# A change to a kernel

A Trainium2 kernel in raw Bass. Each change is traced through the code before it is run; then its result is given, and at the end why.

## The inputs

From the reference program:

~~~python
kernel_name = 'mk_prb_d1_jaxref_r8_a4b6ab'
~~~

The reference program's inputs, by name, type and shape:

~~~text
L0_attn_hidden_states: float32 [4, 256, 256]
L0_attn_w_qkv: float32 [256, 8192]
L0_attn_w_z: float32 [256, 4096]
L0_attn_w_b: float32 [256, 32]
L0_attn_w_a: float32 [256, 32]
L0_attn_w_out: float32 [4096, 256]
L0_attn_conv_w: float32 [8192, 4]
L0_attn_dt_bias: float32 [32]
L0_attn_A_log: float32 [32]
L0_attn_norm_weight: float32 [128]
L0_ffn_router_w: float32 [256, 8]
L0_ffn_w1: float32 [8, 256, 1024]
L0_ffn_w2: float32 [8, 512, 256]
L0_ffn_w_gate: float32 [256, 1024]
L0_ffn_w_up: float32 [256, 1024]
L0_ffn_w_down: float32 [1024, 256]
~~~

## The kernel

This version passes the check below. Parts that the changes do not touch are left out, as marked.

~~~python
from contextlib import ExitStack
import concourse.bass as bass
from concourse import mybir
F32 = mybir.dt.float32
F32R = mybir.dt.float32r
I32 = mybir.dt.int32
U32 = mybir.dt.uint32
ALU = mybir.AluOpType
ACT = mybir.ActivationFunctionType
P = 128
B, S, D = 4, 256, 256
T = B * S
NT = T // P
KD = D // P
HK, HV = 16, 32
REP = HV // HK
E, F = 8, 512
ES = 1024 // F
EA = E + ES
FJ = F // P
KS = 4
NBLK = 2 + 2 * REP
BH = B * REP
NM = BH * 2
C32, C64 = 32, 64
EC = 384
EPS_L2 = 1e-6
EPS_RMS = 1e-6
EPS_LN = 1e-5
LOG1P = 15
def at_least(eng, sem, per_group, group, count):
    value = group * per_group + count
    if isinstance(value, int) and value <= 0:
        return
    eng.wait_ge(sem, value)
def apart(eng, passed):
    eng.sem_inc(passed, 1)
def build(nc, x, w_heads, w_out, w_b, w_a, dt_bias, A_log, norm_w, router_w, w_up, w_down, out):
    n_dram = nc.dram_tensor("n_scratch", (4, 2, REP * B, C32, C32), F32).ap()
    r_dram = nc.dram_tensor("r_scratch", (4, 2 * REP * B, C32, C32), F32).ap()
    eg_dram = nc.dram_tensor("eg_scratch", (HK, REP * B * EC), F32).ap()
    with ExitStack() as ctx:
        def sb(name, shape, dt=F32, where=ctx):
            return where.enter_context(nc.sbuf_tensor(name, shape, dt))
        def sem(name, where=ctx):
            return where.enter_context(nc.semaphore(name))
# ... lines 47 to 55 left out
        nwneg = sb("nwneg", [P, 1])
        with ExitStack() as c1:
# ... lines 58 to 83 left out
            pT = [c1.enter_context(nc.psum_tensor(f"pT{i}", [P, 512], F32)) for i in range(4)]
            pL = c1.enter_context(nc.psum_tensor("pL", [P, NT, E + HV], F32))
            pA = [c1.enter_context(nc.psum_tensor(f"pA{i}", [HV, 512], F32)) for i in range(2)]
# ... lines 87 to 93 left out
            DVE_XN, ACT_STD = 2 * NT + 4, 1
            ACT_XT, ACT_XHI = ACT_STD + 4, ACT_STD + 8
            with nc.Block() as block:
                @block.sync
                def _(sp):
                    sp.dma_start(xn[:], x.rearrange("b (h p) d -> p (b h) d", p=P)).then_inc(x_in, 16)
                    sp.dma_start(acc[:], x.rearrange("b (h p) d -> p (b h) d", p=P)).then_inc(x_in, 16)
                    sp.dma_start(wrb[:, :, 0:E], router_w.rearrange("(k p) e -> p k e", p=P)).then_inc(small_in, 16)
                    sp.dma_start(wrb[:, :, E:], w_b.rearrange("(k p) e -> p k e", p=P)).then_inc(small_in, 16)
                    sp.dma_start(wa[:], w_a.rearrange("(k p) e -> p k e", p=P)).then_inc(small_in, 16)
                    sp.dma_start(dtb[:], dt_bias.rearrange("(h o) -> h o", o=1)).then_inc(small_in, 16)
                    sp.dma_start(alog[:], A_log.rearrange("(h o) -> h o", o=1)).then_inc(small_in, 16)
                    sp.dma_start(nw[:], norm_w.rearrange("(h o) -> h o", o=1)).then_inc(small_in, 16)
                    sp.wait_ge(eg_out, 1)
                    sp.dma_start(eg_dram.rearrange("g (r n) -> (g r) n", r=REP),
                                 egx[:].rearrange("h b n -> h (b n)")).then_inc(x_in, 16)
                    sp.wait_ge(x_in, 48)
                @block.gpsimd
                def _(gp):
                    gp.memset(ident[:], 0.0).then_inc(pool, 1)
                    gp.memset(start[:], 0.0).then_inc(pool, 1)
                    gp.memset(ones[:], 1.0).then_inc(pool, 1)
                    gp.memset(coef[:, E:EA, :], 1.0).then_inc(pool, 1)
                    gp.iota(iota_i[:], pattern=[[1, E]], base=0, channel_multiplier=0).then_inc(pool, 1)
                    gp.wait_ge(pool, 2)
                    for n, tile in enumerate((ident[:], start[:, 0:P], start[:, S:EC])):
                        gp.affine_select(out=tile, in_=tile, compare_op=ALU.not_equal, fill=1.0, base=0,
                                         pattern=[[-1, P]], channel_multiplier=1).then_inc(pool, 1)
                @block.vector
                def _(v):
# ... lines 124 to 146 left out
                    def step(ins):
                        done[0] += 1
                        ins.then_inc(dve, 1)
                        v.wait_ge(dve, done[0])
                    v.wait_ge(pe, 5)
                    v.wait_ge(pool, 8)
                    v.wait_ge(small_in, 96)
                    v.tensor_scalar(nwneg[:], nw[:], -1.0, None, ALU.mult).then_inc(dve, 1)
                    v.tensor_copy(iota_f[:], iota_i[:]).then_inc(dve, 1)
                    done[0] += 2
# ... lines 157 to 191 left out
                N_TOP = DVE_XN + 4 + 2 + 1 + 2 * NT + 2
                N_ABS = N_TOP + 2 + 2
                N_SP = N_ABS + 5 + (LOG1P - 3) // 2 + 4
                @block.scalar
                def _(a):
                    a.wait_ge(dve, 2 * NT + 1)
                    a.activation(rstd[:], rstd[:], ACT.Sqrt).then_inc(act, 1)
                    for n in range(4):
                        a.wait_ge(pe, n + 1)
                        a.copy(xT[:, n // 2, (n % 2) * 512:(n % 2 + 1) * 512], pT[n][:]).then_inc(act, 1)
                    for n in range(4):
                        a.copy(xhi[:, n // 2, (n % 2) * 512:(n % 2 + 1) * 512], pT[n][:]).then_inc(act, 1)
                    a.wait_ge(dve, N_TOP)
                    a.activation(s12[:, 0, :], gap[:], ACT.Sigmoid).then_inc(act, 1)
                    a.activation(s12[:, 1, :], gap[:], ACT.Sigmoid, scale=-1.0).then_inc(act, 1)
                    a.activation(beta[:].rearrange("p g t r -> p t g r"),
                                 pL[:, :, E:].rearrange("p t (g r) -> p t g r", r=REP),
                                 ACT.Sigmoid).then_inc(act, 1)
                    a.wait_ge(small_in, 96)
                    a.activation(nega[:], alog[:], ACT.Exp).then_inc(act, 1)
                    a.wait_ge(dve, N_ABS)
                    a.activation(u[:], u[:], ACT.Exp, scale=-1.0).then_inc(act, 1)
                    a.wait_ge(dve, N_SP)
                    ppv = pp[:].rearrange("h (b s) -> h b s", b=B)
                    a.activation(egx[:, :, 0:S], ppv, ACT.Exp, scale=nega[:]).then_inc(act, 1)
                    a.activation(egx[:, :, S:EC], ppv[:, :, P:S], ACT.Exp, scale=nega[:]).then_inc(act, 1)
                @block.tensor
                def _(te):
                    te.wait_ge(pool, 8)
                    te.wait_ge(dve, DVE_XN)
                    for n in range(4):
                        for t in range(4):
                            ins = te.transpose(pT[n][:, t * P:(t + 1) * P],
                                               xn[:, (n % 2) * 4 + t, (n // 2) * P:(n // 2 + 1) * P], ident[:])
                        ins.then_inc(pe, 1)
                    te.wait_ge(small_in, 96)
                    te.wait_ge(act, ACT_XT)
                    for t in range(NT):
                        for k in range(KD):
                            ins = te.matmul(pL[:, t, :], xT[:, k, t * P:(t + 1) * P], wrb[:, k, :],
                                            start=(k == 0), stop=(k == KD - 1))
                    ins.then_inc(pe, 1)
                    for n in range(2):
                        for k in range(KD):
                            ins = te.matmul(pA[n][:], wa[:, k, :], xT[:, k, n * 512:(n + 1) * 512],
                                            start=(k == 0), stop=(k == KD - 1))
                        ins.then_inc(pe, 1)
        with ExitStack() as c2:
# ... lines 240 to 250 left out
            pG = [c2.enter_context(nc.psum_tensor(f"pG{i}", [P, 512], F32)) for i in range(2)]
            pU = [c2.enter_context(nc.psum_tensor(f"pU{i}", [P, 512], F32)) for i in range(2)]
            pD = [c2.enter_context(nc.psum_tensor(f"pD{i}", [P, 2, D], F32)) for i in range(4)]
# ... lines 254 to 265 left out
            NH = 2 * FJ
            def hslot(j, par):
                return j if j else (0 if par == 0 else FJ)
            with nc.Block() as block:
                @block.sync
                def _(sp):
                    def load(e, par):
                        if not isinstance(e, int):
                            at_least(sp, w_hi, 2, e, -2)
                            apart(sp, passed)
                            at_least(sp, w_lo, 2, e, -2)
                            apart(sp, passed)
                        at_least(sp, w_in, 32, e, 0)
                        sp.dma_start(w1[par][:], w_up[bass.ds(e, 1)].rearrange("o p k f -> p (o k) f")).then_inc(w_in, 16)
                        sp.dma_start(w2[par][:], w_down[bass.ds(e, 1)].rearrange("o p k f -> p (o k) f")).then_inc(w_in, 16)
                    load(0, 0)
                    load(1, 1)
                    with sp.Fori(1, EA // 2) as m:
                        load(m * 2, 0)
                        load(m * 2 + 1, 1)
                @block.gpsimd
                def _(gp):
                    def split(e, par):
                        gp.wait_ge(w_in, e * 32 + 32)
                        at_least(gp, w_hi, 2, e, 2)
                        at_least(gp, down_full, 4, e, -4)
                        gp.tensor_tensor(w1lo[par][:], w1[par][:], w1hi[par][:].bitcast(F32), ALU.subtract).then_inc(w_lo, 1)
                        gp.tensor_tensor(w2lo[par][:], w2[par][:], w2hi[par][:].bitcast(F32), ALU.subtract).then_inc(w_lo, 1)
                    split(0, 0)
                    split(1, 1)
                    with gp.Fori(1, EA // 2) as m:
                        split(m * 2, 0)
                        split(m * 2 + 1, 1)
                @block.scalar
                def _(a):
                    def hi(e, par):
                        a.wait_ge(w_in, e * 32 + 32)
                        at_least(a, down_full, 4, e, -4)
                        a.copy(w1hi[par][:], w1[par][:]).then_inc(w_hi, 1)
                        a.copy(w2hi[par][:], w2[par][:]).then_inc(w_hi, 1)
                    def hidden(e, par, n):
                        j, half = n // 2, n % 2
                        a.wait_ge(gate_full, e * NH + n + 1)
                        at_least(a, hidden_made, NH, e, n - 1)
                        a.activation(sg[n % 2][:], pG[n % 2][:], ACT.Silu).then_inc(silu_made, 1)
                    def parts(e, par, n):
                        j, half = n // 2, n % 2
                        a.wait_ge(hidden_made, e * NH + n + 1)
                        at_least(a, down_full, 4, e, 0 if j else -4)
                        a.copy(hhi[:, hslot(j, par), half * 512:(half + 1) * 512], h32[n % 2][:]).then_inc(hhi_made, 1)
                    def expert(e, par, more):
                        for n in range(NH):
                            hidden(e, par, n)
                            if n:
                                parts(e, par, n - 1)
                            if n == 1 and more:
                                hi(e + 1, 1 - par)
                        parts(e, par, NH - 1)
                    hi(0, 0)
                    expert(0, 0, True)
                    expert(1, 1, True)
                    with a.Fori(1, EA // 2 - 1) as m:
                        expert(m * 2, 0, True)
                        expert(m * 2 + 1, 1, True)
                    expert(EA - 2, 0, True)
                    expert(EA - 1, 1, False)
                @block.vector
                def _(v):
                    def hidden(e, par, n):
                        v.wait_ge(up_full, e * NH + n + 1)
                        v.wait_ge(silu_made, e * NH + n + 1)
                        at_least(v, hhi_made, NH, e, n - 1)
                        at_least(v, hlo_made, NH, e, n - 1)
                        v.tensor_tensor(h32[n % 2][:], pU[n % 2][:], sg[n % 2][:], ALU.mult).then_inc(hidden_made, 1)
                    def parts(e, par, n):
                        j, half = n // 2, n % 2
                        v.wait_ge(hhi_made, e * NH + n + 1)
                        place = (slice(None), hslot(j, par), slice(half * 512, (half + 1) * 512))
                        v.tensor_tensor(hlo[place], h32[n % 2][:], hhi[place].bitcast(F32), ALU.subtract).then_inc(hlo_made, 1)
                    def add(e, par, n):
                        if n == 0:
                            at_least(v, down_added, NT, e, 0)
                            v.tensor_copy(cf[par][:], coef[:, bass.ds(e, 1), :].rearrange("p o t -> p (o t)")).then_inc(cf_made, 1)
                            v.wait_ge(cf_made, e + 1)
                        v.wait_ge(down_full, e * 4 + n + 1)
                        for i in range(2):
                            t = 2 * n + i
                            at_least(v, down_added, NT, e, t + 1 - NT)
                            v.scalar_tensor_tensor(out=acc[:, t, :], in0=pD[n][:, i, :], scalar=cf[par][:, t:t + 1],
                                                   in1=acc[:, t, :], op0=ALU.mult, op1=ALU.add).then_inc(down_added, 1)
                    def expert(e, par, before):
                        for n in range(NH):
                            if n == 2 and before:
                                for i in range(4):
                                    add(e - 1, 1 - par, i)
                            hidden(e, par, n)
                            if n:
                                parts(e, par, n - 1)
                        parts(e, par, NH - 1)
                    expert(0, 0, False)
                    expert(1, 1, True)
                    with v.Fori(1, EA // 2) as m:
                        expert(m * 2, 0, True)
                        expert(m * 2 + 1, 1, True)
                    for n in range(4):
                        add(EA - 1, 1, n)
                    v.wait_ge(down_added, EA * NT)
                @block.tensor
                def _(te):
                    def up(e, par, n):
                        j, half = n // 2, n % 2
                        if n == 0:
                            te.wait_ge(w_hi, e * 2 + 2)
                            te.wait_ge(w_lo, e * 2 + 2)
                        cols = slice(half * 512, (half + 1) * 512)
                        for bank, f0, full, read in ((pG, 0, gate_full, silu_made), (pU, F, up_full, hidden_made)):
                            at_least(te, read, NH, e, n - 1)
                            for k in range(KD):
                                w = (slice(None), k, slice(f0 + j * P, f0 + (j + 1) * P))
                                te.matmul(bank[n % 2][:], w1hi[par][w], xhi[:, k, cols], start=(k == 0), stop=False)
                                te.matmul(bank[n % 2][:], w1hi[par][w], xlo[:, k, cols], start=False, stop=False)
                                ins = te.matmul(bank[n % 2][:], w1lo[par][w], xhi[:, k, cols], start=False, stop=(k == KD - 1))
                            ins.then_inc(full, 1)
                    def down(e, par, n):
                        if n == 0:
                            te.wait_ge(hlo_made, e * NH + NH)
                        at_least(te, down_added, NT, e, 2 * n + 2 - NT)
                        for i in range(2):
                            t = 2 * n + i
                            for j in range(FJ):
                                h = (slice(None), hslot(j, par), slice(t * P, (t + 1) * P))
                                te.matmul(pD[n][:, i, :], hhi[h], w2hi[par][:, j, :], start=(j == 0), stop=False)
                                te.matmul(pD[n][:, i, :], hhi[h], w2lo[par][:, j, :], start=False, stop=False)
                                ins = te.matmul(pD[n][:, i, :], hlo[h], w2hi[par][:, j, :], start=False, stop=(j == FJ - 1))
                        ins.then_inc(down_full, 1)
                    def expert(e, par, before):
                        up(e, par, 0)
                        up(e, par, 1)
                        if before:
                            for n in range(4):
                                down(e - 1, 1 - par, n)
                        for n in range(2, NH):
                            up(e, par, n)
                    expert(0, 0, False)
                    expert(1, 1, True)
                    with te.Fori(1, EA // 2) as m:
                        expert(m * 2, 0, True)
                        expert(m * 2 + 1, 1, True)
                    for n in range(4):
                        down(EA - 1, 1, n)
        with ExitStack() as c3:
            wraw = sb("wraw", [P, KD * NBLK * P + (2 + REP) * KS], F32, c3)
            whi = [sb(f"whi{i}", [P, KD, NBLK * P], F32R, c3) for i in range(2)]
            wlo = [sb(f"wlo{i}", [P, KD, NBLK * P], F32R, c3) for i in range(2)]
            taps = [sb(f"taps{i}", [P, 2 + REP, KS], F32, c3) for i in range(2)]
            wo = [sb(f"wo{i}", [P, REP, D], F32, c3) for i in range(2)]
            eg = sb("eg", [P, REP, B, EC], F32, c3)
            conv = [sb(f"conv{i}", [P, 2, S], F32, c3) for i in range(2)]
            kq = sb("kq", [P, B, 2, S], F32, c3)
            vT = sb("vT", [P, REP, T], F32, c3)
            gated = vT
            sq = sb("sq", [P, BH, S], F32, c3)
            zs = sb("zs", [P, REP, T], F32, c3)
            vn = sb("vn", [P, NM, P], F32, c3)
            se = [sb(f"se{i}", [P, 2, NT], F32, c3) for i in range(2)]
            rk2 = sb("rk2", [P, NT], F32, c3)
            wneg = sb("wneg", [P, NT, REP], F32, c3)
            ssk = sb("ssk", [P, NT], F32, c3)
            half = sb("half", [P, NT], F32, c3)
            decay = [sb(f"decay{i}", [P, EC], F32, c3) for i in range(2)]
            nm = [sb(f"nm{i}", [P, BH, 2, EC], F32, c3) for i in range(2)]
            rb = sb("rb", [4 * NM, C32, C32], F32, c3)
            prod = sb("prod", [4 * NM, 256], F32, c3)
            rc = sb("rc", [P, NM, C32], F32, c3)
            rf = sb("rf", [P, NM, P], F32, c3)
            an = sb("an", [P, NM, P], F32, c3)
            zz = an
            t64 = sb("t64", [C64, NM, C64], F32, c3)
            tc2 = sb("tc2", [P, NM, C32], F32, c3)
            p1 = sb("p1", [P, NM, C32], F32, c3)
            p2 = sb("p2", [C64, NM, C64], F32, c3)
            epsq = sb("epsq", [P, NT], F32, c3)
            f2 = sb("f2", [P, NT, REP], F32, c3)
            fr = sb("fr", [P, NT, REP], F32, c3)
            pj = [c3.enter_context(nc.psum_tensor(f"pj{i}", [P, 2, S], F32)) for i in range(2)]
            pk1 = c3.enter_context(nc.psum_tensor("pk1", [P, 2, S], F32))
            pk2 = c3.enter_context(nc.psum_tensor("pk2", [P, 2, P], F32))
            ra = [c3.enter_context(nc.psum_tensor(f"ra{i}", [P, 512], F32)) for i in range(2)]
            rv = [c3.enter_context(nc.psum_tensor(f"rv{i}", [P, 512], F32)) for i in range(2)]
            head_w_in = sem("head_weights_in", c3)
            w_hi = sem("head_hi_made", c3)
            w_lo = sem("head_lo_made", c3)
            wo_in = sem("w_out_in", c3)
            eg_in = sem("decays_in", c3)
# ... lines 460 to 465 left out
            small = sem("key_scales", c3)
            sk_made = sem("key_norms_made", c3)
            kk_full = sem("kk_full", c3)
            decay_made = sem("decay_made", c3)
            nm_made = sem("nm_made", c3)
            blocks_out_sem = sem("blocks_out", c3)
            r_out = sem("inverse_blocks_out", c3)
            rb_in = sem("blocks_in", c3)
            elim = sem("elimination_step", c3)
            back_in = sem("inverse_blocks_in", c3)
            tt_made = sem("block_transposes_made", c3)
            a_full = sem("ra_full", c3)
            a_free = sem("ra_emptied", c3)
            v_full = sem("rv_full", c3)
            v_free = sem("rv_emptied", c3)
            o_sq = sem("output_squared", c3)
            f_step = sem("norm_factor_step", c3)
            f_root = sem("norm_factor_root", c3)
            acc_step = sem("acc_first_head", c3)
            init = sem("heads_init", c3)
            out_sem = sem("out_written", c3)
            NELIM = 2 * (C32 - 2) + 1
            ORDER = ("P0 TR0 TR1 P1 TR2 TR3 P2 P3 SQ LA1 W P4 LA2 K0 LB1_0 LB1_1 P5 K1 LB2_0 LB2_1 P6 K2 "
                     "U1_0 U1_1 P7 K3 N21_0 N21_1 VX U2_0 U2_1 VT0 VT1 VT2 VT3 O0 O1 O2 O3 P8 P9 SO P10 OUT0 OUT1 P11 "
                     "OUT2 OUT3 OUT4 OUT5 OUT6 OUT7").split()
            RING_A = {"TR": 4, "LA1": 1, "LB1": 2, "U1": 2, "U2": 2, "VT": 4}
            RING_V = {"SQ": 1, "LA2": 1, "LB2": 2, "N21": 2, "O": 4, "SO": 1, "OUT": 8}
            def kind(item):
                return item.split("_")[0] if "_" in item else (item if item in ("LA1", "LA2", "SQ", "SO", "W", "VX") else item.rstrip("0123456789"))
            FRONT = {"P", "SQ", "K", "VT", "VX"}
            AFIRST, VFIRST = RING_A["VT"], RING_V["SQ"]
            APER, VPER = sum(RING_A.values()), sum(RING_V.values())
            class Iteration:
                def __init__(self, b, odd, front=True, back=True, weights=True):
                    self.b, self.odd = b, odd
                    self.items = [i for i in ORDER if (weights if i == "W" else front if kind(i) in FRONT else back)]
                    self.abase = AFIRST + APER * b if back else 0
                    self.vbase = VFIRST + VPER * b if back else 0
                    aodd = (AFIRST + APER * odd) % 2 if back else 0
                    vodd = (VFIRST + VPER * odd) % 2 if back else 0
                    ring_a = [i for i in self.items if kind(i) in RING_A]
                    ring_v = [i for i in self.items if kind(i) in RING_V]
                    self.apos = {i: n for n, i in enumerate(ring_a)}
                    self.vpos = {i: n for n, i in enumerate(ring_v)}
                    self.abank = {i: ra[(aodd + n) % 2] for n, i in enumerate(ring_a)}
                    self.vbank = {i: rv[(vodd + n) % 2] for n, i in enumerate(ring_v)}
                def a(self, item):
                    return self.abase + self.apos[item] + 1
                def v(self, item):
                    return self.vbase + self.vpos[item] + 1
                def a_before(self, item):
                    if isinstance(self.b, int) and self.b <= 0:
                        return AFIRST if self.b == 0 and kind(item) in FRONT else 0
                    return AFIRST + APER * (self.b - 1) + FULL_A[item] + 1
                def v_before(self, item):
                    if isinstance(self.b, int) and self.b <= 0:
                        return VFIRST if self.b == 0 and kind(item) in FRONT else 0
                    return VFIRST + VPER * (self.b - 1) + FULL_V[item] + 1
            FULL_A = {i: n for n, i in enumerate([i for i in ORDER if kind(i) in RING_A])}
            FULL_V = {i: n for n, i in enumerate([i for i in ORDER if kind(i) in RING_V])}
            NG = HK
            def iterations(eng, run):
                run(Iteration(-1, 1, back=False))
                run(Iteration(0, 0))
                with eng.Fori(0, (NG - 4) // 2) as m:
                    run(Iteration(m * 2 + 1, 1))
                    run(Iteration(m * 2 + 2, 0))
                run(Iteration(NG - 3, 1))
                run(Iteration(NG - 2, 0, weights=False))
                run(Iteration(NG - 1, 1, front=False, weights=False))
            def number(item):
                return int(item.split("_")[1]) if "_" in item else int(item[len(kind(item)):])
            def col(half_):
                return slice(half_ * 512, (half_ + 1) * 512)
            block = c3.enter_context(nc.Block())
            @block.sync
            def _(sp):
                def load_weights(n):
                    at_least(sp, w_hi, 1, n, 0)
                    apart(sp, passed)
                    at_least(sp, w_lo, 2, n, 0)
                    sp.dma_start(wraw[:], w_heads[bass.ds(n, 1)].rearrange("o p f -> p (o f)")).then_inc(head_w_in, 16)
                def load_decays(n):
                    at_least(sp, decay_made, 2 * B, n, 0)
                    sp.dma_start(eg[:].rearrange("p r b s -> p (r b s)"),
                                 eg_dram[bass.ds(n, 1), :].rearrange("o n -> (o n)").partition_broadcast(P)).then_inc(eg_in, 16)
                def load_w_out(n, par):
                    if not isinstance(n, int) or n >= 2:
                        sp.wait_ge(v_free, VFIRST + VPER * (n - 1))
                        apart(sp, passed)
                    at_least(sp, wo_in, 16, n, 0)
                    sp.dma_start(wo[par][:], w_out[bass.ds(n, 1)].rearrange("o p r d -> p (o r) d")).then_inc(wo_in, 16)
                def blocks_out(n, par):
                    at_least(sp, nm_made, 16, n, 16)
                    for q in range(4):
                        for c in range(2):
                            sp.dma_start(n_dram[q, c].rearrange("m i c -> i m c"),
                                         nm[par][C32 * q:C32 * (q + 1), :, 0, S * c + C32 * q:S * c + C32 * (q + 1)]
                                         ).then_inc(blocks_out_sem, 16)
                    at_least(sp, blocks_out_sem, 128, n, 128)
                    apart(sp, passed)
                    at_least(sp, r_out, 16, n, 0)
                    sp.dma_start(rb[:], n_dram.rearrange("q h m i c -> (q h m) i c")).then_inc(rb_in, 16)
                def blocks_back(n, it):
                    sp.wait_ge(elim, NELIM * n + NELIM)
                    sp.dma_start(r_dram.rearrange("q m i c -> (q m) i c"), rb[:]).then_inc(r_out, 16)
                    sp.wait_ge(r_out, 16 * n + 16)
                    apart(sp, passed)
                    at_least(sp, a_full, 1, it.a_before("U2_1"), 0)
                    for q in range(4):
                        rows = slice(C32 * q, C32 * (q + 1))
                        src = r_dram[q].rearrange("m i c -> i m c")
                        sp.dma_start(rc[rows, :, :], src).then_inc(back_in, 16)
                        sp.dma_start(rf[rows, :, C32 * q:C32 * (q + 1)], src).then_inc(back_in, 16)
                sp.wait_ge(init, 4)
                load_weights(0)
                load_decays(0)
                load_w_out(0, 0)
                def run(it):
                    b = it.b
                    if "LA1" in it.items:
                        blocks_back(b, it)
                    if "W" in it.items:
                        load_weights(b + 2)
                    if "K3" in it.items:
                        blocks_out(b + 1, 1 - it.odd)
                        if "W" in it.items:
                            load_decays(b + 2)
                        if "LA1" in it.items:
                            load_w_out(b + 1, 1 - it.odd)
                    else:
                        out_v = out.rearrange("b (h p) d -> p (b h) d", p=P)
                        for t in range(0, NT, 4):
                            sp.wait_ge(v_free, it.v(f"OUT{t + 3}"))
                            sp.dma_start(out_v[:, t:t + 4, :], acc[:, t:t + 4, :]).then_inc(out_sem, 16)
                        sp.wait_ge(out_sem, 32)
                iterations(sp, run)
            @block.gpsimd
            def _(gp):
                def split_lo(n, par):
                    gp.wait_ge(head_w_in, 16 * n + 16)
                    at_least(gp, pj_full, 12, n, -12)
                    at_least(gp, conv_step, 24, n, -24)
                    apart(gp, passed)
                    gp.tensor_copy(taps[par][:], wraw[:, KD * NBLK * P:].rearrange("p (c k) -> p c k", k=KS)).then_inc(w_lo, 1)
                    gp.wait_ge(w_hi, n + 1)
                    gp.tensor_tensor(wlo[par][:], wraw[:, 0:KD * NBLK * P].rearrange("p (k f) -> p k f", k=KD),
                                     whi[par][:].bitcast(F32), ALU.subtract).then_inc(w_lo, 1)
                def key_norms(n, par, it):
                    gp.wait_ge(small, 3 * n + 1)
                    at_least(gp, a_free, 1, it.a_before("VT3"), 0)
                    gp.tensor_tensor(ssk[:], se[par][:, 0, :], half[:], ALU.pow).then_inc(sk_made, 1)
                def eliminate(n):
                    gp.wait_ge(rb_in, 16 * n + 16)
                    apart(gp, passed)
                    gp.memset(rb[:].rearrange("p i c -> p (i c)")[:, 0:C32 * C32:C32 + 1], 1.0).then_inc(elim, 1)
                    count = 1
                    for t in range(C32 - 2, 0, -1):
                        w = C32 - 1 - t
                        tmp = prod[:, 0:t * w].rearrange("p (i c) -> p i c", c=w)
                        gp.wait_ge(elim, n * NELIM + count)
                        gp.tensor_tensor(tmp, rb[:, 0:t, t:t + 1].to_broadcast([4 * NM, t, w]),
                                         rb[:, t:t + 1, t + 1:].to_broadcast([4 * NM, t, w]), ALU.mult).then_inc(elim, 1)
                        gp.wait_ge(elim, n * NELIM + count + 1)
                        gp.tensor_tensor(rb[:, 0:t, t + 1:], rb[:, 0:t, t + 1:], tmp, ALU.add).then_inc(elim, 1)
                        count += 2
                gp.memset(rf[:], 0.0).then_inc(init, 1)
                gp.memset(t64[:], 0.0).then_inc(init, 1)
                gp.memset(half[:], 0.5).then_inc(init, 1)
                gp.memset(prod[:], 0.0).then_inc(init, 1)
                gp.wait_ge(init, 4)
                split_lo(0, 0)
                def run(it):
                    for item in it.items:
                        if item == "W":
                            split_lo(it.b + 2, it.odd)
                        elif item == "SQ":
                            key_norms(it.b + 1, 1 - it.odd, it)
                        elif item == "K3":
                            eliminate(it.b + 1)
                iterations(gp, run)
            @block.scalar
            def _(a):
                def split_hi(n, par):
                    a.wait_ge(head_w_in, 16 * n + 16)
                    at_least(a, pj_full, 12, n, -12)
                    a.copy(whi[par][:], wraw[:, 0:KD * NBLK * P].rearrange("p (k f) -> p k f", k=KD)).then_inc(w_hi, 1)
                def tap(n, par, j):
                    a.wait_ge(pj_full, 12 * n + j + 1)
                    if j == 0:
                        a.wait_ge(w_lo, 2 * n + 1)
                    at_least(a, silu_made, 8, n, j - 1)
                    a.activation(conv[j % 2][:], pj[j % 2][:], ACT.Copy,
                                 scale=taps[par][:, j // 2, KS - 1:KS]).then_inc(tap_made, 1)
                def silu(n, it, j):
                    a.wait_ge(conv_step, 24 * n + 3 * (j + 1))
                    if j < 4:
                        at_least(a, kk_full, B, n, 0)
                        a.activation(kq[:, 2 * (j % 2):2 * (j % 2) + 2, j // 2, :], conv[j % 2][:], ACT.Silu).then_inc(silu_made, 1)
                    else:
                        at_least(a, v_full, 1, it.v_before("OUT7"), 0)
                        a.activation(vT[:, j // 2 - 2, col(j % 2)], conv[j % 2][:].rearrange("p b s -> p (b s)"),
                                     ACT.Silu).then_inc(silu_made, 1)
                def gate(n, it, j):
                    a.wait_ge(pj_full, 12 * n + j + 1)
                    if "O3" in it.items:
                        a.wait_ge(v_free, it.v("O3"))
                    a.activation(zs[:, (j - 8) // 2, col(j % 2)], pj[j % 2][:].rearrange("p b s -> p (b s)"),
                                 ACT.Silu).then_inc(z_made, 1)
                def run(it):
                    b, odd, items = it.b, it.odd, it.items
                    n, par = b + 1, 1 - odd
                    for item in items:
                        k = kind(item)
                        if item == "W":
                            split_hi(b + 2, odd)
                        elif k == "P":
                            j = number(item)
                            if j < 8:
                                tap(n, par, j)
                                if j not in (0, 4):
                                    silu(n, it, j - 1)
                            else:
                                gate(n, it, j)
                        elif item == "SQ":
                            silu(n, it, 3)
                            a.wait_ge(silu_made, 8 * n + 4)
                            at_least(a, v_full, 1, it.v_before("SO"), 0)
                            a.activation(sq[:].rearrange("p (b r) s -> p b r s", r=2), kq[:], ACT.Square).then_inc(sq_made, 1)
                        elif item == "VX":
                            silu(n, it, 7)
                        elif k == "TR":
                            i = number(item)
                            a.wait_ge(a_full, it.a(item))
                            a.copy(an[:, 4 * i:4 * i + 4, :].rearrange("p m t -> p (m t)"), it.abank[item][:]).then_inc(a_free, 1)
                        elif item == "LA1":
                            a.wait_ge(a_full, it.a(item))
                            bank = it.abank[item]
                            a.copy(p1[0:C32].rearrange("p m t -> p (m t)"), bank[0:C32, :])
                            a.copy(p1[C64:C64 + C32].rearrange("p m t -> p (m t)"), bank[C64:C64 + C32, :]).then_inc(a_free, 1)
                        elif k == "LB1":
                            i = number(item)
                            a.wait_ge(a_full, it.a(item))
                            a.copy(p2[:, 8 * i:8 * i + 8, :].rearrange("p m t -> p (m t)"), it.abank[item][0:C64, :]).then_inc(a_free, 1)
                        elif k in ("U1", "U2"):
                            i, c = number(item), int(k == "U2")
                            a.wait_ge(a_full, it.a(item))
                            a.copy(zz[:, c * BH + 4 * i:c * BH + 4 * i + 4, :], it.abank[item][:].rearrange("p (m t) -> p m t", t=P)).then_inc(a_free, 1)
                        elif k == "VT":
                            i = number(item)
                            a.wait_ge(a_full, it.a(item))
                            if i == 0:
                                a.wait_ge(sk_made, n + 1)
                            for r in range(REP):
                                for c in range(2):
                                    ins = a.activation(vn[:, c * BH + 2 * i + r, :], it.abank[item][:, (2 * r + c) * P:(2 * r + c + 1) * P],
                                                       ACT.Copy, scale=ssk[:, 2 * i + c:2 * i + c + 1])
                            ins.then_inc(a_free, 1)
                        elif k == "O":
                            i = number(item)
                            a.wait_ge(v_full, it.v(item))
                            a.activation(sq[:, 2 * i:2 * i + 2, :], it.vbank[item][:].rearrange("p (r s) -> p r s", r=2),
                                         ACT.Square).then_inc(o_sq, 1)
                        elif item == "SO":
                            a.wait_ge(v_free, it.v(item))
                            a.activation(fr[:], f2[:], ACT.Sqrt).then_inc(f_root, 1)
                split_hi(0, 0)
                iterations(a, run)
            @block.vector
            def _(v):
                def convolve(n, par, j):
                    v.wait_ge(tap_made, 8 * n + j + 1)
                    for s in range(1, KS):
                        if s > 1:
                            v.wait_ge(conv_step, 24 * n + 3 * j + s - 1)
                        y = conv[j % 2][:, :, s:S]
                        v.scalar_tensor_tensor(out=y, in0=pj[j % 2][:, :, 0:S - s],
                                               scalar=taps[par][:, j // 2, KS - 1 - s:KS - s], in1=y,
                                               op0=ALU.mult, op1=ALU.add).then_inc(conv_step, 1)
# ... lines 745 to 761 left out
                def run(it):
# ... lines 763 to 766 left out
                    for item in items:
# ... lines 768 to 770 left out
                        elif item == "SQ":
# ... lines 772 to 781 left out
                            v.wait_ge(small, 3 * n + 3)
                            v.tensor_scalar(se[par][:, 1, :], se[par][:, 1, :], EPS_RMS * P, None, ALU.mult).then_inc(v_free, 1)
                        elif k == "K":
                            decays(n, par, number(item))
                        elif item == "LA1":
                            v.wait_ge(back_in, 128 * b + 128)
                            v.transpose(t64[0:C32, :, 0:C32], rc[0:C32]).then_inc(tt_made, 1)
                            v.transpose(t64[C32:C64, :, C32:C64], rc[C32:C64]).then_inc(tt_made, 1)
                            v.transpose(tc2[C64:C64 + C32], rc[C64:C64 + C32]).then_inc(tt_made, 1)
                        elif item == "LA2":
                            v.wait_ge(v_full, it.v(item))
                            bank = it.vbank[item][:].rearrange("p (m t) -> p m t", t=C32)
                            v.tensor_copy(rf[0:C32, :, C32:C64], bank[0:C32])
                            v.tensor_copy(t64[C32:C64, :, 0:C32], bank[C32:C64])
                            v.tensor_copy(rf[C64:C64 + C32, :, C64 + C32:P], bank[C64:C64 + C32]).then_inc(v_free, 1)
                        elif k == "LB2":
                            i = number(item)
                            v.wait_ge(v_full, it.v(item))
                            v.tensor_copy(rf[0:C64, 8 * i:8 * i + 8, C64:P],
                                          it.vbank[item][0:C64].rearrange("p (m t) -> p m t", t=C64)).then_inc(v_free, 1)
                        elif k == "N21":
                            i = number(item)
                            v.wait_ge(v_full, it.v(item))
                            part = vn[:, BH + 4 * i:BH + 4 * i + 4, :]
                            v.tensor_tensor(part, it.vbank[item][:].rearrange("p (m t) -> p m t", t=P), part, ALU.add).then_inc(v_free, 1)
                        elif k == "O":
                            i = number(item)
                            if i == 0:
                                v.wait_ge(z_made, 4 * b + 4)
                                if "VT3" in items:
                                    v.wait_ge(a_full, it.a("VT3"))
                            v.wait_ge(o_sq, 4 * b + i + 1)
                            v.scalar_tensor_tensor(out=gated[:, :, i * S:(i + 1) * S],
                                                   in0=it.vbank[item][:].rearrange("p (r s) -> p r s", r=2),
                                                   scalar=nwneg[:, 0:1], in1=zs[:, :, i * S:(i + 1) * S],
                                                   op0=ALU.mult, op1=ALU.mult).then_inc(v_free, 1)
                        elif item == "SO":
                            v.wait_ge(v_full, it.v(item))
                            v.scalar_tensor_tensor(out=f2[:], in0=it.vbank[item][:, 0:NT * REP].rearrange("p (t r) -> p t r", r=REP),
                                                   scalar=1.0 / P, in1=se[odd][:, 1, :].unsqueeze(2).to_broadcast([P, NT, REP]),
                                                   op0=ALU.mult, op1=ALU.add).then_inc(v_free, 1)
                        elif k == "OUT":
                            t = number(item)
                            if t == 0:
# ... lines 826 to 833 left out
                            v.scalar_tensor_tensor(out=acc[:, t, :], in0=bank[:, D:2 * D], scalar=fr[:, t, 1:2], in1=acc[:, t, :],
                                                   op0=ALU.mult, op1=ALU.add).then_inc(v_free, 1)
                iterations(v, run)
            @block.tensor
            def _(te):
                def project(n, par, j):
                    if j == 0:
                        te.wait_ge(w_hi, n + 1)
                        te.wait_ge(w_lo, 2 * n + 2)
                    if j < 2:
                        at_least(te, z_made, 4, n, j - 1)
                    elif j < 10:
                        te.wait_ge(conv_step, 24 * n + 3 * (j - 1))
                    else:
                        te.wait_ge(z_made, 4 * n + j - 9)
                    bank, cols = pj[j % 2][:].rearrange("p b s -> p (b s)"), col(j % 2)
                    for k in range(KD):
                        w = (slice(None), k, slice(j // 2 * P, (j // 2 + 1) * P))
# ... lines 852 to 855 left out
                def fill_a(it, item, after=None):
                    place = it.apos[item] - 1 if after is None else max(it.apos[item] - 1, it.apos[after] + 1)
                    at_least(te, a_free, 1, it.abase, place)
                    return it.abank[item]
                def fill_v(it, item, after=None):
                    place = it.vpos[item] - 1 if after is None else max(it.vpos[item] - 1, it.vpos[after] + 1)
                    at_least(te, v_free, 1, it.vbase, place)
                    return it.vbank[item]
                def diagonal(par, m):
                    return nm[par][:, m % BH, 0, S * (m // BH):S * (m // BH) + P]
                def run(it):
                    b, odd, items = it.b, it.odd, it.items
                    n, par = b + 1, 1 - odd
                    for item in items:
# ... lines 870 to 913 left out
                        elif item == "LA2":
                            te.wait_ge(a_free, it.a("LA1"))
                            te.wait_ge(tt_made, 3 * b + 3)
                            bank = fill_v(it, item)
# ... lines 918 to 926 left out
                        elif k == "LB1":
                            i = number(item)
                            te.wait_ge(v_free, it.v("LA2"))
                            bank = fill_a(it, item)
                            apart(te, passed)
# ... lines 932 to 944 left out
                        elif k in ("U1", "U2"):
                            i, c = number(item), int(k == "U2")
                            if c == 0:
                                te.wait_ge(v_free, it.v(f"LB2_{i}"))
                            else:
                                te.wait_ge(v_free, it.v(f"N21_{i}"))
                            bank = fill_a(it, item)
                            for q in range(4):
# ... lines 953 to 963 left out
                        elif k == "O":
                            i = number(item)
                            te.wait_ge(a_free, it.a("U2_1"))
                            bank = fill_v(it, item)
                            for r in range(REP):
# ... lines 969 to 981 left out
                        elif k == "OUT":
# ... lines 983 to 988 left out
                            ins.then_inc(v_full, 1)
                te.wait_ge(init, 4)
                iterations(te, run)
def kernel(L0_attn_hidden_states, L0_attn_w_qkv, L0_attn_w_z, L0_attn_w_b, L0_attn_w_a, L0_attn_w_out, L0_attn_conv_w,
# ... lines 993 to 997 left out
    def blocks(w, first, count):
        w = np.asarray(w)[:, first * P:(first + HK * count) * P]
        return w.reshape(KD, P, HK, count, P).transpose(2, 1, 0, 3, 4)
    def conv_blocks(w, first, count):
        return np.asarray(w)[first * P:(first + HK * count) * P].reshape(HK, count, P, KS).transpose(0, 2, 1, 3)
# ... lines 1003 to 1007 left out
    gate = np.asarray(L0_ffn_w_gate).reshape(D, ES, F)
# ... lines 1009 to 1020 left out
    args = {name: nc.dram_tensor(name, a.shape, mybir.dt.from_np(a.dtype), kind="ExternalInput").ap()
            for name, a in arrays.items()}
    out = nc.dram_tensor("out", (B, S, D), F32, kind="ExternalOutput").ap()
# ... lines 1024 to 1027 left out
~~~

## The check

Each version is built for the chip and then run in the instruction-level simulator with its race detector on. The run must end, and the outputs must be finite and agree with the reference within bounds. A version can fail by a data race, a semaphore race, a deadlock, NaN or inf, wrong values, a read of memory that it has not written, or a refusal by the build. The simulator fills memory that was never written with NaN and refuses most reads of bytes that still belong to an earlier tile.

## Change 1, to the kernel above

~~~diff
--- before.py
+++ after.py
@@ -425,7 +425,7 @@
             vT = sb("vT", [P, REP, T], F32, c3)
             gated = vT
             sq = sb("sq", [P, BH, S], F32, c3)
-            zs = sb("zs", [P, REP, T], F32, c3)
+            zs = [sb(f"zs{i}", [P, REP, T], F32, c3) for i in range(2)]
             vn = sb("vn", [P, NM, P], F32, c3)
             se = [sb(f"se{i}", [P, 2, NT], F32, c3) for i in range(2)]
             rk2 = sb("rk2", [P, NT], F32, c3)
@@ -434,17 +434,17 @@
             half = sb("half", [P, NT], F32, c3)
             decay = [sb(f"decay{i}", [P, EC], F32, c3) for i in range(2)]
             nm = [sb(f"nm{i}", [P, BH, 2, EC], F32, c3) for i in range(2)]
-            rb = sb("rb", [4 * NM, C32, C32], F32, c3)
-            prod = sb("prod", [4 * NM, 256], F32, c3)
+            halves = [sb(f"halves{i}", [P, NM * C64], F32, c3) for i in range(2)]
+            rb = halves[0][C64:P].rearrange("p (i c) -> p i c", c=C32)
+            p2 = halves[0][0:C64].rearrange("p (m t) -> p m t", t=C64)
+            prod = halves[1][C64:P, 0:256]
+            t64 = halves[1][0:C64].rearrange("p (m t) -> p m t", t=C64)
             rc = sb("rc", [P, NM, C32], F32, c3)
             rf = sb("rf", [P, NM, P], F32, c3)
             an = sb("an", [P, NM, P], F32, c3)
             zz = an
-            t64 = sb("t64", [C64, NM, C64], F32, c3)
             tc2 = sb("tc2", [P, NM, C32], F32, c3)
             p1 = sb("p1", [P, NM, C32], F32, c3)
-            p2 = sb("p2", [C64, NM, C64], F32, c3)
-            epsq = sb("epsq", [P, NT], F32, c3)
             f2 = sb("f2", [P, NT, REP], F32, c3)
             fr = sb("fr", [P, NT, REP], F32, c3)
             pj = [c3.enter_context(nc.psum_tensor(f"pj{i}", [P, 2, S], F32)) for i in range(2)]
@@ -485,9 +485,9 @@
             init = sem("heads_init", c3)
             out_sem = sem("out_written", c3)
             NELIM = 2 * (C32 - 2) + 1
-            ORDER = ("P0 TR0 TR1 P1 TR2 TR3 P2 P3 SQ LA1 W P4 LA2 K0 LB1_0 LB1_1 P5 K1 LB2_0 LB2_1 P6 K2 "
-                     "U1_0 U1_1 P7 K3 N21_0 N21_1 VX U2_0 U2_1 VT0 VT1 VT2 VT3 O0 O1 O2 O3 P8 P9 SO P10 OUT0 OUT1 P11 "
-                     "OUT2 OUT3 OUT4 OUT5 OUT6 OUT7").split()
+            ORDER = ("P0 TR0 P1 TR1 P2 TR2 P3 TR3 P4 SQ W K0 P5 K1 LA1 P6 K2 LA2 P7 K3 LB1_0 LB1_1 P8 LB2_0 LB2_1 P9 "
+                     "U1_0 U1_1 VX N21_0 N21_1 P10 U2_0 U2_1 VT0 VT1 P11 VT2 VT3 O0 O1 O2 O3 SO "
+                     "OUT0 OUT1 OUT2 OUT3 OUT4 OUT5 OUT6 OUT7").split()
             RING_A = {"TR": 4, "LA1": 1, "LB1": 2, "U1": 2, "U2": 2, "VT": 4}
             RING_V = {"SQ": 1, "LA2": 1, "LB2": 2, "N21": 2, "O": 4, "SO": 1, "OUT": 8}
             def kind(item):
@@ -565,10 +565,10 @@
                     at_least(sp, blocks_out_sem, 128, n, 128)
                     apart(sp, passed)
                     at_least(sp, r_out, 16, n, 0)
-                    sp.dma_start(rb[:], n_dram.rearrange("q h m i c -> (q h m) i c")).then_inc(rb_in, 16)
+                    sp.dma_start(rb, n_dram.rearrange("q h m i c -> (q h m) i c")).then_inc(rb_in, 16)
                 def blocks_back(n, it):
                     sp.wait_ge(elim, NELIM * n + NELIM)
-                    sp.dma_start(r_dram.rearrange("q m i c -> (q m) i c"), rb[:]).then_inc(r_out, 16)
+                    sp.dma_start(r_dram.rearrange("q m i c -> (q m) i c"), rb).then_inc(r_out, 16)
                     sp.wait_ge(r_out, 16 * n + 16)
                     apart(sp, passed)
                     at_least(sp, a_full, 1, it.a_before("U2_1"), 0)
@@ -613,12 +613,16 @@
                                      whi[par][:].bitcast(F32), ALU.subtract).then_inc(w_lo, 1)
                 def key_norms(n, par, it):
                     gp.wait_ge(small, 3 * n + 1)
+                    at_least(gp, elim, NELIM, n, 0)
                     at_least(gp, a_free, 1, it.a_before("VT3"), 0)
                     gp.tensor_tensor(ssk[:], se[par][:, 0, :], half[:], ALU.pow).then_inc(sk_made, 1)
-                def eliminate(n):
+                def eliminate(n, it):
                     gp.wait_ge(rb_in, 16 * n + 16)
+                    gp.wait_ge(sk_made, n + 1)
+                    if "W" in it.items:
+                        gp.wait_ge(w_lo, 2 * n + 4)
                     apart(gp, passed)
-                    gp.memset(rb[:].rearrange("p i c -> p (i c)")[:, 0:C32 * C32:C32 + 1], 1.0).then_inc(elim, 1)
+                    gp.memset(rb.rearrange("p i c -> p (i c)")[:, 0:C32 * C32:C32 + 1], 1.0).then_inc(elim, 1)
                     count = 1
                     for t in range(C32 - 2, 0, -1):
                         w = C32 - 1 - t
@@ -630,9 +634,10 @@
                         gp.tensor_tensor(rb[:, 0:t, t + 1:], rb[:, 0:t, t + 1:], tmp, ALU.add).then_inc(elim, 1)
                         count += 2
                 gp.memset(rf[:], 0.0).then_inc(init, 1)
-                gp.memset(t64[:], 0.0).then_inc(init, 1)
+                gp.memset(t64, 0.0).then_inc(init, 1)
                 gp.memset(half[:], 0.5).then_inc(init, 1)
-                gp.memset(prod[:], 0.0).then_inc(init, 1)
+                gp.wait_ge(init, 3)
+                gp.memset(prod, 0.0).then_inc(init, 1)
                 gp.wait_ge(init, 4)
                 split_lo(0, 0)
                 def run(it):
@@ -642,7 +647,7 @@
                         elif item == "SQ":
                             key_norms(it.b + 1, 1 - it.odd, it)
                         elif item == "K3":
-                            eliminate(it.b + 1)
+                            eliminate(it.b + 1, it)
                 iterations(gp, run)
             @block.scalar
             def _(a):
@@ -666,11 +671,10 @@
                         at_least(a, v_full, 1, it.v_before("OUT7"), 0)
                         a.activation(vT[:, j // 2 - 2, col(j % 2)], conv[j % 2][:].rearrange("p b s -> p (b s)"),
                                      ACT.Silu).then_inc(silu_made, 1)
-                def gate(n, it, j):
+                def gate(n, par, it, j):
+                    at_least(a, v_free, 1, it.v_before("O3"), 0)
                     a.wait_ge(pj_full, 12 * n + j + 1)
-                    if "O3" in it.items:
-                        a.wait_ge(v_free, it.v("O3"))
-                    a.activation(zs[:, (j - 8) // 2, col(j % 2)], pj[j % 2][:].rearrange("p b s -> p (b s)"),
+                    a.activation(zs[par][:, (j - 8) // 2, col(j % 2)], pj[j % 2][:].rearrange("p b s -> p (b s)"),
                                  ACT.Silu).then_inc(z_made, 1)
                 def run(it):
                     b, odd, items = it.b, it.odd, it.items
@@ -686,7 +690,7 @@
                                 if j not in (0, 4):
                                     silu(n, it, j - 1)
                             else:
-                                gate(n, it, j)
+                                gate(n, par, it, j)
                         elif item == "SQ":
                             silu(n, it, 3)
                             a.wait_ge(silu_made, 8 * n + 4)
@@ -813,7 +817,7 @@
                             v.wait_ge(o_sq, 4 * b + i + 1)
                             v.scalar_tensor_tensor(out=gated[:, :, i * S:(i + 1) * S],
                                                    in0=it.vbank[item][:].rearrange("p (r s) -> p r s", r=2),
-                                                   scalar=nwneg[:, 0:1], in1=zs[:, :, i * S:(i + 1) * S],
+                                                   scalar=nwneg[:, 0:1], in1=zs[odd][:, :, i * S:(i + 1) * S],
                                                    op0=ALU.mult, op1=ALU.mult).then_inc(v_free, 1)
                         elif item == "SO":
                             v.wait_ge(v_full, it.v(item))
~~~

### Trace

**Step 1. Hunks in order.**
- `zs` becomes two buffers of [128,2,1024].
- `rb`, `p2`, `prod`, `t64` become partition halves of `halves[0]` and `halves[1]`; `epsq` goes.
- ORDER is reshuffled: P4 precedes SQ, K0/K1 precede LA1, P8..P10 move forward.
- The `rb[:]` operands in the DMAs become `rb`.
- `key_norms` gains an `elim` wait; `eliminate` gains `sk_made` and `w_lo` waits.
- The memsets of `t64` and `prod` use the new views, with `wait_ge(init, 3)` between.
- `gate` takes `par`, waits on the previous iteration's O3, and writes `zs[par]`.
- Vector O reads `zs[odd]`.

**Step 2. Shapes of the halves.** NM = 16, so 4*NM = 64 and each row holds NM*C64 = 1024 floats. `rb` is partitions 64..127, 1024 = 32*32. `p2` is partitions 0..63, 16*64. `t64` is partitions 0..63 of `halves[1]`. `prod` is partitions 64..127, columns 0:256; the largest t*(31-t) is 15*16 = 240. No two views share a byte. GpSimd's operands `rb` and `prod` all start at partition 64, dim 0 steps one row, and later dims stay inside the row. The scalar copies to `p2` and vector transposes to `t64` keep their old partitions.

**Step 3. Space.** zs adds 8192 B. The old four plus epsq took 4096+1024+4096+4096+32 = 13344; the new pair takes 8192. Net growth is 3040 B. The c3 tensors come to: wraw 6208, whi 12288, wlo 12288, taps 128, wo 4096, eg 12288, conv 4096, kq 8192, vT 8192, sq 8192, zs 16384, vn 8192, se/rk2/wneg/ssk/half 288, decay 3072, nm 49152, halves 8192, rc 2048, rf 8192, an 8192, tc2 and p1 4096, f2 and fr 128. Sum 183904 B. The outer tensors are left out; acc, xhi and xlo at their apparent shapes add 24576 (208480), and ident, start, ones, coef, beta perhaps another 3.9 KB, near 212400. The Trainium skill gives about 208 KiB = 212992 usable. It appears to fit narrowly, but the exact total cannot be formed.

**Step 4. Init.** The gp increments are rf, t64, half (3), then a wait for 3, then prod (4). The wait is met only by the three memsets already issued. The other engines wait for 4. Closed.

**Step 5. Ring numbering.** Does the reorder disturb `a()` or `v()`? Ring A is still TR0-3, LA1, LB1 x2, U1 x2, U2 x2, VT0-3 = 15. Ring V is SQ, LA2, LB2 x2, N21 x2, O0-3, SO, OUT0-7 = 19. Relative order is unchanged, so banks and counts match.

**Step 6. zs hazard.** Is the slot free when gate writes it? In iteration b, n = b+1 and the slot is `1 - odd`. Its previous reader is O in iteration b-1, whose `odd` equals this par. `v_before("O3")` gives 1+19*(b-1)+FULL_V+1, exactly that O3. For b = -1 and 0, "O" is not in FRONT, so the value is 0: slots 0 and 1 are first used then. For b = 1 it is 1+0+9+1 = 11, O3 of iteration 0 (vpos of O3 in iteration 0 is 9). For b = 14 the same formula holds. The reader: `v.wait_ge(z_made, 4 * b + 4)` covers all four gates of head b, written to slot `1-odd(b-1)` = `odd(b)`. Ordered both ways.

**Step 7. P4 before SQ.** Scalar runs tap 4, then silu 3. tap(4) waits silu_made 8n+3, which silu 2 at P3 supplies; it writes conv[0] while silu 3 reads conv[1]. silu 3 waits conv_step 24n+12, supplied by convolve 3. tap(5) waits 8n+4, supplied by silu 3 at SQ, ahead of P5. Tensor P4 waits conv_step 24n+9. No cycle in the printed waits.

**Step 8. P8, P9 before VX.** Tensor P8 waits 24n+21 (convolve 6), P9 waits 24n+24 (convolve 7); taps 6 and 7 precede on scalar at P6/P7. tap(7) needs 8n+6, silu 5, issued at P6. silu 7 at VX needs convolve 7; conv[1] is not rewritten until tap(1) of the next head, which waits 8(n+1). P10 waits z_made 4n+1, gate 8. P0 of the next head waits 4n+3 in this head's terms, gate 10. The pj banks are safe.

**Step 9. vT and gated.** silu 4 waits v_full of the prior OUT7. O0 waits `a_full` of VT3 before writing gated. The moves leave VT before O. At b = 0, scalar's VT3 of iteration -1 has already waited a_full. Closed.

**Step 10. gp waits.** key_norms: elim >= 61*n, exactly the total after eliminate(n-1), issued earlier; n = 0 waits nothing. eliminate: sk_made n+1 comes from SQ earlier in the same iteration. w_lo 2n+4 is the count after split_lo(n+1) = split_lo(b+2), issued at W before K3. At b = -1 that is 4, after heads 0 and 1; at b = 13 it is 2*14+4 = 32; b = 14 has no W and skips it. Exact in all cases.

**Step 11. LA1 after K1; deadlock.** SP's blocks_back(b) waits elim of head b (gp K3 in b-1), its own store to `r_dram` and U2_1 of b-1, nothing of another engine in iteration b. load_weights(b+2) follows, so scalar and gp at W proceed. DVE LA1 needs back_in 128b+128, from SP. t64 and rf are rewritten only after the prior U2_1 through that same chain. K0 moving ahead of LA1 touches nm[1-odd], while this iteration's TR items use the other head's slot; the prior blocks_out of that slot finished before vector's LA1 of b-1. The lines of `decays` and tensor's K are left out.

**Step 12. Leftovers.** `rb` DMAs remain [64,32,32] on both sides. epsq has no printed reader. Three waits ahead of one gp instruction already occur in `split`.

**Step 13. Weighing.** No printed line gives a fault. The riskiest new access is gate's early write to `zs[par]`, closed by `at_least(a, v_free, 1, it.v_before("O3"), 0)`. Remaining doubt is the narrow SBUF total and the unprinted K lines. The forecast is a pass.

Verdict before the run: it passes the check (chance of passing: 79 in 100).

### Result

The version passed the check.

## Why change 1 passed

A near version failed with a data race:

~~~text
RaceCondition: Serialization hazard (Pool instruction with Q7 core 4 writing SBUF partitions 64-79 then Pool instruction with Q7 core 0 writing SBUF partitions 64-79): the earlier instruction is Pool instruction #36 and engine Pool is only synchronized with Pool instructions through #33 when the current instruction issues; two Q7 cores both reading, or both writing, the same 16 SBUF partitions at the same time can corrupt data and hang the Pool engine (seen on trn2 hardware). Make the Pool engine wait for the earlier instruction's completion before it issues the current one.
Earlier instruction:
[cut]
~~~

From that version to this one:

~~~diff
--- before.py
+++ after.py
@@ -614,8 +614,12 @@
                 def key_norms(n, par, it):
                     gp.wait_ge(small, 3 * n + 1)
+                    at_least(gp, elim, NELIM, n, 0)
                     at_least(gp, a_free, 1, it.a_before("VT3"), 0)
                     gp.tensor_tensor(ssk[:], se[par][:, 0, :], half[:], ALU.pow).then_inc(sk_made, 1)
-                def eliminate(n):
+                def eliminate(n, it):
                     gp.wait_ge(rb_in, 16 * n + 16)
+                    gp.wait_ge(sk_made, n + 1)
+                    if "W" in it.items:
+                        gp.wait_ge(w_lo, 2 * n + 4)
                     apart(gp, passed)
                     gp.memset(rb.rearrange("p i c -> p (i c)")[:, 0:C32 * C32:C32 + 1], 1.0).then_inc(elim, 1)
@@ -633,4 +637,5 @@
                 gp.memset(t64, 0.0).then_inc(init, 1)
                 gp.memset(half[:], 0.5).then_inc(init, 1)
+                gp.wait_ge(init, 3)
                 gp.memset(prod, 0.0).then_inc(init, 1)
                 gp.wait_ge(init, 4)
@@ -643,5 +648,5 @@
                             key_norms(it.b + 1, 1 - it.odd, it)
                         elif item == "K3":
-                            eliminate(it.b + 1)
+                            eliminate(it.b + 1, it)
                 iterations(gp, run)
             @block.scalar
~~~

The riskiest part is moving `rb` and `prod` to partitions 64 to 127 of `halves`. A Pool instruction's cores are counted from its operand's start partition (settled fact, borne out by the message), so core 0 serves 64-79 for `prod` but core 4 serves them for a 128-partition operand. The Trainium skill adds that consecutive Pool instructions are no barrier between cores.

The near version lacked `gp.wait_ge(init, 3)`, so `gp.memset(half[:], 0.5)` (core 4) was followed unwaited by `gp.memset(prod, 0.0)` (core 0). That is likely the named pair: instructions #34 to #36 are not yet synchronized, which would fit the three memsets `rf`, `t64`, `half`. The message does not name the operands; `wlo` followed by the `rb` memset has the same form.

Every crossing is now waited for:
- into the upper half by `init` 3, then by `sk_made` n+1 and `w_lo` 2n+4 before `eliminate`;
- back by `gp.wait_ge(init, 4)` and by `at_least(gp, elim, NELIM, n, 0)` before the `ssk` write.

Without "W" (n = 15), the `w_lo` work of head 15 was already awaited at n = 14. Before the change, the printed Pool operands all started at partition 0, so each core kept its own partitions.

On a chip. No chip run of this version is shown, and a pass in the simulator leaves that open.

The trace in hindsight. The forecast was right, but its reasons miss the real risk: no step compares which Q7 core serves partitions 64-79. Step 2 records that `rb` and `prod` "start at partition 64" and stops at legality. Step 10 recounts the added waits correctly (61*n, 4, 32) but only for reachability, not for what they protect. Step 13 then names the early `zs[par]` write as the riskiest new access and passes over the Q7 crossing, which is the fault that the near version had.

Step 4 is false: "The other engines wait for 4". Printed `init` waits for 4 stand on sync, gpsimd and tensor only; scalar begins with `split_hi(0, 0)`. Step 4 also closes `init` 3 without naming the `half`/`prod` crossing.

The zs, ring and pj counts in steps 5 to 8 hold. Step 3 (outer tensors guessed) and step 11 (`decays`, tensor K left out) rested on unseen lines; the pass settles space and build, and the K ordering for the checker.

To carry over. When Pool operands move to a new start partition, list each neighbouring pair of Pool instructions whose starts differ and require a completion wait on the earlier one in both directions, because different Q7 cores then serve the same 16 partitions.
